# A change to a kernel

A Trainium2 kernel in Tile. Each change is traced through the code before it is run; then its result is given, and at the end why.

## The inputs

From the reference program:

~~~python
kernel_name = 'mk_gnn_ffn_d4_gnn_r16_d9afd5'
~~~

The reference program's inputs, by name, type and shape:

~~~text
x: float32 [625, 512]
src: int32 [20000]
dst: int32 [20000]
edge_type_32: int32 [20000]
edge_weight: float32 [20000]
edge_weight1: float32 [20000, 1]
L0_gnn_weight: float32 [8, 512, 512]
L0_gnn_bias: float32 [512]
L0_ffn_Wg: float32 [512, 16]
L0_ffn_bg: float32 [16]
L0_ffn_We: float32 [16, 512, 512]
L0_ffn_be: float32 [16, 512]
L1_gnn_W_conv: float32 [512, 128]
L1_gnn_b_conv: float32 [128]
L1_gnn_W_lin: float32 [128, 512]
L1_gnn_b_lin: float32 [512]
L1_ffn_gate_weight: float32 [1, 512, 8]
L1_ffn_experts: float32 [8, 512, 512]
L2_gnn_bases: float32 [8, 512, 512]
L2_gnn_w_comp: float32 [32, 8]
L2_gnn_h_bias: float32 [512]
L2_ffn_W_ih: float32 [4, 2048, 512]
L2_ffn_W_hh: float32 [4, 2048, 512]
L2_ffn_b_ih: float32 [4, 2048]
L2_ffn_b_hh: float32 [4, 2048]
L2_ffn_W_sel: float32 [4, 1536]
L2_ffn_b_sel: float32 [4]
L3_gnn_W1: float32 [512, 1024]
L3_gnn_att_src1: float32 [4, 256]
L3_gnn_att_dst1: float32 [4, 256]
L3_gnn_b1: float32 [1024]
L3_gnn_W2: float32 [1024, 1024]
L3_gnn_att_src2: float32 [4, 256]
L3_gnn_att_dst2: float32 [4, 256]
L3_gnn_b2: float32 [1024]
L3_gnn_fcW: float32 [1024, 512]
L3_gnn_fcb: float32 [512]
L3_ffn_r_w1: float32 [512, 128]
L3_ffn_r_b1: float32 [128]
L3_ffn_r_w2: float32 [128, 3]
L3_ffn_r_b2: float32 [3]
L3_ffn_wq0: float32 [512, 512]
L3_ffn_wk0: float32 [512, 512]
L3_ffn_wv0: float32 [512, 512]
L3_ffn_wo0: float32 [512, 512]
L3_ffn_wq1: float32 [512, 512]
L3_ffn_wk1: float32 [512, 256]
L3_ffn_wv1: float32 [512, 256]
L3_ffn_wo1: float32 [512, 512]
L3_ffn_wq2: float32 [512, 512]
L3_ffn_wk2: float32 [512, 64]
L3_ffn_wv2: float32 [512, 64]
L3_ffn_wo2: float32 [512, 512]
~~~

## The kernel

This version passes the check below. Parts that the changes do not touch are left out, as marked.

~~~python
from contextlib import ExitStack
import concourse.bass as bass
import concourse.tile as tile
from concourse import mybir
from concourse._compat import with_exitstack
from concourse.masks import make_identity
F32 = mybir.dt.float32
F16 = mybir.dt.float16
BF16 = mybir.dt.bfloat16
I32 = mybir.dt.int32
U32 = mybir.dt.uint32
AF = mybir.ActivationFunctionType
ALU = mybir.AluOpType
AX = mybir.AxisListType
PSUM = bass.MemoryType.PSUM
DRAM = bass.MemoryType.DRAM
N = 625
D = 512
E = 20000
P = 125
NT = N // P
DC = D // 128
EC = E // P
SPLIT = ((0, 512), (512, N))
class _Kernel:
    def __init__(self, tc, a, out):
        self.tc, self.nc, self.a, self.out = tc, tc.nc, a, out
    def row_bcast(self, ap, n, parts=P):
        return bass.AP(tensor=ap.tensor, offset=ap.offset, ap=[[0, parts], [1, n]])
    def layer_norm(self, pool):
        nc, x = self.nc, self.x
        st = pool.tile([P, NT, 6], F32, name="ln_st")
        mv = pool.tile([P, NT, 2], F32, name="ln_mv")
        rs = pool.tile([P, NT], F32, name="ln_rs")
        xn = pool.tile([P, NT, D], F32, name="ln_x")
# ... lines 36 to 46 left out
    def transpose_nodes(self, src, dst, psum):
        nc = self.nc
        for t in range(NT):
            ps = psum.tile([128, DC, P], F32, name="tr_ps")
            for c in range(DC):
                nc.tensor.transpose(ps[:, c, :], src[:, t, c * 128 : (c + 1) * 128], self.ident[:P, :P])
            nc.vector.tensor_copy(dst[:, :, t * P : (t + 1) * P], ps)
    def setup(self, ctx):
        tc, nc, a = self.tc, self.nc, self.a
        const = self.const = ctx.enter_context(tc.tile_pool(name="const", bufs=1))
        self.dram = ctx.enter_context(tc.tile_pool(name="dram", bufs=1, space=DRAM))
        self.x = const.tile([P, NT, D], F32, name="x")
        nc.sync.dma_start(self.x, a["x"].rearrange("(t p) c -> p t c", p=P))
        self.ident = const.tile([128, 128], F32, name="ident")
        make_identity(nc, self.ident)
        self.eps = const.tile([P, 1], F32, name="eps")
        nc.vector.memset(self.eps, 1e-5)
        self.ones = const.tile([128, 128], F32, name="ones")
        nc.vector.memset(self.ones, 1.0)
        self.iota = const.tile([P, N], F16, name="iota")
        nc.gpsimd.iota(self.iota, pattern=[[1, N]], base=0, channel_multiplier=0,
                       allow_small_or_imprecise_dtypes=True)
        self.node = const.tile([P, NT], F32, name="node")
        nc.gpsimd.iota(self.node, pattern=[[P, NT]], base=0, channel_multiplier=1,
                       allow_small_or_imprecise_dtypes=True)
        self.graph()
    def graph(self):
        tc, nc, a, const = self.tc, self.nc, self.a, self.const
        self.src_i = const.tile([P, EC], I32, name="src_i")
        f = {n: const.tile([P, EC], F32, name=n) for n in ("src", "dst", "type", "ew", "ew1")}
        self.src, self.dst, self.type, self.ew, self.ew1 = f.values()
        self.codes = const.tile([1, EC + 1], I32, name="codes")
        self.count = const.tile([P, NT, N], F32, name="count")
        self.deg_w = const.tile([P, NT], F32, name="deg_w")
        HI = EC - 128
        parts = ((0, 128), (128, HI))
        with tc.tile_pool(name="edges", bufs=1) as pool, tc.tile_pool(
            name="edges_ps", bufs=1, space=PSUM
        ) as psum:
            for i, (name, key) in enumerate((("dst", "dst"), ("src", "src"), ("ew", "edge_weight"),
                                             ("ew1", "edge_weight1"), ("type", "edge_type_32"))):
                integer = name in ("dst", "src", "type")
                ps = psum.tile([P, EC], F32, name=f"{name}_ps")
                if name == "dst":
                    code_ps = psum.tile([1, EC], F32, name="code_ps")
                for at, rows in parts:
                    raw = pool.tile([rows, P], I32 if integer else F32, name=f"{name}_raw{at}")
# ... lines 94 to 97 left out
                    if integer:
                        rf = pool.tile([rows, P], F32, name=f"{name}_rf{at}")
                        nc.vector.tensor_copy(rf, raw)
                    nc.tensor.transpose(ps[:, at : at + rows], rf, self.ident[:rows, :rows])
                    if name == "dst":
                        ends = pool.tile([rows, 2], F32, name=f"ends{at}")
                        tile_of = pool.tile([rows, 2], F32, name=f"tile_of{at}")
                        code = pool.tile([rows, 1], F32, name=f"code{at}")
# ... lines 106 to 123 left out
        with tc.tile_pool(name="graph", bufs=1) as pool, tc.tile_pool(
            name="graph_ps", bufs=1, space=PSUM
        ) as psum:
            w3 = pool.tile([P, EC, 3], BF16, name="w3")
            rest = pool.tile([P, EC], F32, name="w_rest")
# ... lines 129 to 133 left out
            main = [psum.tile([P, 512], F32, name=f"cnt{t}") for t in range(NT)]
            side = [psum.tile([P, 512], F32, name=f"cnt_side{i}") for i in range(2)]
# ... lines 136 to 138 left out
            s1 = pool.tile([P, NS, 640], BF16, name="src_1h")
            d1 = pool.tile([P, NS, N], BF16, name="dst_1h")
            s_dve, s_act, s_out = (tc.alloc_semaphore("graph_" + n) for n in ("dve", "act", "out"))
            DVE, ACT = nc.vector, nc.scalar
            def passes(slot, t):
                lhs = d1[:, slot, t * P : (t + 1) * P]
                yield lhs, s1[:, slot, :512], main[t]
                yield lhs, s1[:, slot, 512 : 512 + W3], tail[t]
# ... lines 147 to 163 left out
    def chunks(self, slots, ready, passes, s_out):
        tc, nc = self.tc, self.nc
        PE = nc.tensor
# ... lines 167 to 208 left out
    def gather_sum(self, table, width, index, weight, finish):
        tc, nc = self.tc, self.nc
        with tc.tile_pool(name="gather", bufs=6) as gp, tc.tile_pool(
            name="wonehot", bufs=4
        ) as oh, tc.tile_pool(name="gather_ps", bufs=1, space=PSUM) as psum:
            acc = [psum.tile([P, 512], F32, name=f"acc{t}") for t in range(NT)]
            for c in range(EC):
                m = gp.tile([P, width], F32, name="msg")
# ... lines 217 to 220 left out
                w1 = oh.tile([P, N], F32, name="dst_w")
# ... lines 222 to 228 left out
    def bias_row(self, pool, key, name="bias"):
        b = pool.tile([P, D], F32, name=name)
        self.nc.sync.dma_start(b, self.row_bcast(self.a[key], D))
        return b
    def inv_sqrt(self, pool, deg, name):
        nc = self.nc
        shape = list(deg.shape)
        r = pool.tile(shape, F32, name=name)
        pos = pool.tile(shape, F32, name=name + "_pos")
        nc.vector.tensor_scalar(r, deg, 1e-30, None, op0=ALU.max)
        nc.scalar.activation(r, r, AF.Sqrt)
        nc.vector.reciprocal(r, r)
        nc.vector.tensor_scalar(pos, deg, 0.0, None, op0=ALU.is_gt)
        nc.vector.tensor_mul(r, r, pos)
        return r
    def store(self):
        self.nc.sync.dma_start(self.out.rearrange("(t p) c -> p t c", p=P), self.x)
    def l0_gnn(self):
        tc, nc, a, x = self.tc, self.nc, self.a, self.x
        K = 8
        with ExitStack() as ctx:
            pool = ctx.enter_context(tc.tile_pool(name="ch", bufs=1))
            wp = ctx.enter_context(tc.tile_pool(name="ch_w", bufs=2))
            tp = ctx.enter_context(tc.tile_pool(name="ch_t", bufs=3))
            xn = self.layer_norm(pool)
            bias = self.bias_row(pool, "L0_gnn_bias")
            lap = pool.tile([P, NT, N], F32, name="lap")
            with tc.tile_pool(name="ch_deg", bufs=1) as dp, tc.tile_pool(
                name="ch_deg_ps", bufs=1, space=PSUM
            ) as psum:
                col = psum.tile([P, NT], F32, name="deg_col")
                row = psum.tile([P, 1024], F32, name="deg_row")
# ... lines 261 to 276 left out
            psum = ctx.enter_context(tc.tile_pool(name="ch_ps", bufs=1, space=PSUM))
            acc = [psum.tile([P, D], F32, name=f"ch_acc{t}") for t in range(NT)]
            prev, cur = None, xn
            for k in range(K):
                w = wp.tile([128, DC, D], F32, name="ch_wk")
                nc.sync.dma_start(w, a["L0_gnn_weight"][k].rearrange("(c p) o -> p c o", p=128))
                if k:
                    nxt = tp.tile([P, NT, D], F32, name="ch_x")
                    for t in range(NT):
                        ps = psum.tile([P, D], F32, name="ch_l", bufs=2)
# ... lines 287 to 296 left out
                xT = wp.tile([128, DC, N], F32, name="ch_xT")
                for t in range(NT):
                    ps = psum.tile([128, DC, P], F32, name="ch_tr")
# ... lines 300 to 310 left out
    def l0_ffn(self):
        tc, nc, a, x = self.tc, self.nc, self.a, self.x
        NE = 16
        with tc.tile_pool(name="sw", bufs=1) as pool, tc.tile_pool(
            name="sw_ps", bufs=2, space=PSUM
        ) as psum, tc.tile_pool(name="sw_ps1", bufs=1, space=PSUM) as ps1:
            wg = pool.tile([128, DC, NE], F32, name="wg")
            nc.sync.dma_start(wg, a["L0_ffn_Wg"].rearrange("(c p) e -> p c e", p=128))
            bg = pool.tile([1, NE], F32, name="bg")
            nc.sync.dma_start(bg, a["L0_ffn_bg"].rearrange("(o e) -> o e", o=1))
            xn = self.layer_norm(pool)
            mean = pool.tile([128, DC], F32, name="mean")
            pm = ps1.tile([128, DC], F32, name="mean_ps")
# ... lines 324 to 328 left out
            pl = ps1.tile([1, NE], F32, name="gate_ps")
            for c in range(DC):
                nc.tensor.matmul(pl, mean[:, c : c + 1], wg[:, c, :], start=c == 0, stop=c == DC - 1)
            sc = pool.tile([1, NE], F32, name="scores")
            st = pool.tile([1, 4], F32, name="sm")
# ... lines 334 to 338 left out
            mx = pool.tile([1, 8], F32, name="mx")
            ix = pool.tile([1, 8], U32, name="ix")
            nc.vector.max_with_indices(mx, ix, sc)
            e = nc.sync.value_load(ix[0:1, 0:1], min_val=0, max_val=NE - 1)
            w = pool.tile([128, DC, D], F32, name="we")
# ... lines 344 to 346 left out
            b = pool.tile([1, D], F32, name="be")
            nc.sync.dma_start(b, a["L0_ffn_be"][bass.ds(e, 1), :])
            pg = ps1.tile([P, 1], F32, name="gate_col")
            nc.tensor.matmul(pg, self.ones[:1, :P], mx[:, 0:1], start=True, stop=True)
            gate = pool.tile([P, 1], F32, name="gate")
            nc.vector.tensor_copy(gate, pg)
            xT = pool.tile([128, DC, N], F32, name="xT")
            self.transpose_nodes(xn, xT, psum)
            for t in range(NT):
                ps = psum.tile([P, D], F32, name="y_ps")
# ... lines 357 to 362 left out
    def l1_gnn(self):
        tc, nc, a, x = self.tc, self.nc, self.a, self.x
        H = 128
        with tc.tile_pool(name="gc", bufs=1) as pool:
            wc = pool.tile([128, DC, H], F32, name="wc")
            nc.sync.dma_start(wc, a["L1_gnn_W_conv"].rearrange("(c p) h -> p c h", p=128))
            wl = pool.tile([H, D], F32, name="wl")
            nc.sync.dma_start(wl, a["L1_gnn_W_lin"])
            bc = pool.tile([P, H], F32, name="bc")
            nc.sync.dma_start(bc, self.row_bcast(a["L1_gnn_b_conv"], H))
            bias = self.bias_row(pool, "L1_gnn_b_lin")
            table = self.dram.tile([N, H], F32, name="conv_table")
            xn = self.layer_norm(pool)
            deg = pool.tile([P, NT], F32, name="deg")
            nc.vector.tensor_scalar_add(deg, self.deg_w, 1.0)
            dinv = self.inv_sqrt(pool, deg, "dinv")
            h = pool.tile([P, NT, H], F32, name="h")
            agg = pool.tile([P, NT, H], F32, name="agg")
            with tc.tile_pool(name="gc_ps", bufs=2, space=PSUM) as psum:
                xT = pool.tile([128, DC, N], F32, name="xT")
                self.transpose_nodes(xn, xT, psum)
                for t in range(NT):
                    ps = psum.tile([P, H], F32, name="h_ps")
# ... lines 386 to 390 left out
            def finish(t, ps):
                nc.vector.tensor_add(agg[:, t, :], ps, h[:, t, :])
                nc.vector.scalar_tensor_tensor(agg[:, t, :], agg[:, t, :], dinv[:, t : t + 1], bc,
                                               op0=ALU.mult, op1=ALU.add)
            self.gather_sum(table, H, self.src_i, self.ew, finish)
            with tc.tile_pool(name="gc_ps2", bufs=2, space=PSUM) as psum, tc.tile_pool(
                name="gc2", bufs=2
            ) as p2:
                for t in range(NT):
                    pt = psum.tile([H, P], F32, name="aggT_ps")
                    nc.tensor.transpose(pt, agg[:, t, :], self.ident[:P, :P])
                    aT = p2.tile([H, P], F32, name="aggT")
                    nc.scalar.copy(aT, pt)
                    ps = psum.tile([P, D], F32, name="lin_ps")
# ... lines 405 to 407 left out
    def l1_ffn(self):
        tc, nc, a, x = self.tc, self.nc, self.a, self.x
        NE, ITERS = 8, 8
        M = N // NE
        self.rel = ExitStack()
        bpool = self.rel.enter_context(tc.tile_pool(name="bases", bufs=1))
        self.bases = bpool.tile([128, 8, DC, D], F32, name="bases")
        for b in range(8):
            nc.scalar.dma_start(self.bases[:, b], a["L2_gnn_bases"][b].rearrange("(c p) o -> p c o", p=128))
        with ExitStack() as ctx:
            pool = ctx.enter_context(tc.tile_pool(name="ec", bufs=1))
            p2 = ctx.enter_context(tc.tile_pool(name="ec2", bufs=2))
            psum = ctx.enter_context(tc.tile_pool(name="ec_ps", bufs=2, space=PSUM))
            gw = pool.tile([128, DC, NE], F32, name="gw")
            nc.sync.dma_start(gw, a["L1_ffn_gate_weight"].rearrange("h (c p) e -> p (h c) e", p=128))
            xn = self.layer_norm(pool)
            xT = pool.tile([128, DC, N], F32, name="xT")
            self.transpose_nodes(xn, xT, psum)
            g = pool.tile([P, NT, NE], F32, name="gates")
            for t in range(NT):
                ps = psum.tile([P, NE], F32, name="small_ps")
# ... lines 429 to 432 left out
            for _ in range(ITERS):
                ps = psum.tile([P, NE], F32, name="small_ps")
                for t in range(NT):
                    nc.tensor.matmul(ps, self.ones[:P, :P], g[:, t, :], start=t == 0, stop=t == NT - 1)
                rc = p2.tile([P, NE], F32, name="rc")
                nc.vector.reciprocal(rc, ps)
                nc.vector.tensor_mul(g, g, rc[:, None, :].to_broadcast([P, NT, NE]))
                rr = p2.tile([P, NT], F32, name="rr")
# ... lines 441 to 443 left out
            before = pool.tile([P, NT, N], BF16, name="before")
# ... lines 445 to 447 left out
            gt = pool.tile([P, NT, NE], F32, name="greater")
            eq = pool.tile([P, NT, NE], F32, name="equal")
            scratch = pool.tile([P, N], BF16, name="scratch")
            for e in range(NE):
                pr = psum.tile([P, 1024], F32, name="row_ps", bufs=1)
# ... lines 453 to 456 left out
                row = p2.tile([P, N], F32, name="row")
# ... lines 458 to 466 left out
            sel = pool.tile([P, NT, NE], F32, name="sel")
            nc.vector.tensor_scalar(sel, gt, float(M), None, op0=ALU.is_lt)
            free = pool.tile([P, NT, NE], F32, name="free")
# ... lines 470 to 474 left out
            for e in range(NE):
                w = p2.tile([128, DC, D], F32, name="expert")
                nc.sync.dma_start(w, a["L1_ffn_experts"][e].rearrange("(c p) o -> p c o", p=128))
                for t in range(NT):
                    ps = psum.tile([P, D], F32, name="y_ps")
# ... lines 480 to 484 left out
    def l2_gnn(self):
        tc, nc, a, x = self.tc, self.nc, self.a, self.x
        R, NB = 32, 8
        table = self.dram.tile([N * R, D], F32, name="rel_table")
        with self.rel as ctx:
            bases = self.bases
            pool = ctx.enter_context(tc.tile_pool(name="rg", bufs=1))
            p2 = ctx.enter_context(tc.tile_pool(name="rg2", bufs=2))
            p3 = ctx.enter_context(tc.tile_pool(name="rg3", bufs=3))
            comb = pool.tile([128, 128], F32, name="comb")
# ... lines 495 to 501 left out
            xT = pool.tile([128, DC, N], F32, name="xT")
            with tc.tile_pool(name="rg_ln", bufs=1) as lp, tc.tile_pool(
# ... lines 504 to 506 left out
            with tc.tile_pool(name="rg_psb", bufs=2, space=PSUM) as psb, tc.tile_pool(
                name="rg_psc", bufs=3, space=PSUM
            ) as psc:
                def products(lo):
                    hi = min(lo + 128, N)
                    y = p2.tile([128, NB, D], F32, name="by_basis")
                    for b in range(NB):
                        ps = psb.tile([128, D], F32, name="y_ps")
# ... lines 515 to 521 left out
                    yt = p2.tile([128, 8, D], F32, name="node_basis")
# ... lines 523 to 526 left out
                def relations(lo, y):
                    for n in range(lo, min(lo + 128, N), 16):
                        m = min(16, N - n)
                        yt = y[:, (n - lo) // 16]
                        h = p3.tile([128, 4, D], F32, name="h_rel")
                        for half in range(2):
                            if 8 * half >= m:
                                break
                            ps = psc.tile([128, 2, D], F32, name="h_ps")
# ... lines 536 to 560 left out
        wpool = self.cell.enter_context(tc.tile_pool(name="whh", bufs=1))
        self.whh = {s: wpool.tile([128, DC, DC, D], F32, name=f"whh{s}") for s in range(4)}
        with tc.tile_pool(name="rs", bufs=1) as pool:
            bias = self.bias_row(pool, "L2_gnn_h_bias")
            row = pool.tile([P, EC], F32, name="row_f")
            idx = pool.tile([P, EC], I32, name="row_i")
# ... lines 567 to 570 left out
            with tc.tile_pool(name="rel_in", bufs=1) as sp, tc.tile_pool(
                name="rel_ps", bufs=1, space=PSUM
            ) as psum:
                NS = 6
                acc = [psum.tile([P, D], F32, name=f"acc{t}") for t in range(NT)]
                for ps in acc:
                    nc.vector.memset(ps, 0.0)
                msg = sp.tile([P, NS, D], F32, name="msg")
                d1 = sp.tile([P, NS, N], F32, name="dst_w")
                s_dve, s_out, s_whh = (tc.alloc_semaphore("rel_" + n) for n in ("dve", "out", "whh"))
                s_msg = [tc.alloc_semaphore(f"rel_msg{i}") for i in range(NS)]
                def passes(slot, t):
                    yield d1[:, slot, t * P : (t + 1) * P], msg[:, slot, :], acc[t]
# ... lines 584 to 606 left out
    def load_set(self, s, blocks=slice(0, DC)):
        w = self.whh[s]
        return [
            self.nc.sync.dma_start(
                w[32 * j : 32 * j + 32, blocks].rearrange("n b j g -> n b (j g)"),
                self.a["L2_ffn_W_hh"][s, j].rearrange("(b n) g -> n b g", n=32)[:, blocks],
            )
            for j in range(DC)
        ]
    def l2_ffn(self):
        tc, nc, a, x = self.tc, self.nc, self.a, self.x
        S, ROW, LG = 4, 2058, 5
        with self.cell as ctx:
            gxp = self.dram.tile([N, DC, 3, ROW], BF16, name="gxp")
            bias3 = self.dram.tile([3, 4 * S * D], BF16, name="bias3")
            wl = ctx.enter_context(tc.tile_pool(name="cell_wl", bufs=1)).tile([128, 2, DC, S], F32, name="wl")
            wt = a["L2_ffn_W_sel"]
            for v in range(2):
                for j in range(DC):
                    nc.gpsimd.dma_start(
                        wl[32 * j : 32 * j + 32, v],
                        bass.AP(tensor=wt.tensor, offset=wt.offset + ((1 - v) * D + j * 128) * S,
                                ap=[[S, 32], [32 * S, DC], [1, S]]),
                    )
            with ExitStack() as gin:
                pool = gin.enter_context(tc.tile_pool(name="gin", bufs=1))
                p2 = gin.enter_context(tc.tile_pool(name="gin2", bufs=2))
                def summands(out, value, rest):
                    nc.scalar.copy(out(0), value)
                    nc.vector.tensor_sub(rest, value, out(0))
                    nc.scalar.copy(out(1), rest)
                    nc.vector.tensor_sub(out(2), rest, out(1))
                wih = a["L2_ffn_W_ih"].rearrange("(k p) (q c) -> p q k c", p=128, q=2)
                last = self.whh[S - 1].rearrange("p (i q) k n -> p i q k n", i=2)
                def load(c):
                    w = last[:, c % 2]
                    for q in range(2):
                        nc.scalar.dma_start(w[:, q], wih[:, q, :, c * D : (c + 1) * D])
                    return w
                w = load(0)
                F = 4 * S * D // 128
                bb = pool.tile([128, 2, F], F32, name="bb")
                for i, key in enumerate(("L2_ffn_b_ih", "L2_ffn_b_hh")):
                    nc.sync.dma_start(bb[:, i], a[key].rearrange("(p f) -> p f", f=F))
                b3 = pool.tile([128, 3, F], BF16, name="b3")
# ... lines 652 to 654 left out
                ones3 = pool.tile([3, P], BF16, name="ones3")
                nc.vector.memset(ones3, 1.0)
                wsel = pool.tile([128, 3, DC, S], F32, name="wsel")
# ... lines 658 to 661 left out
                wsb = pool.tile([128, 2, DC, S], BF16, name="wsb")
                identb = pool.tile([128, 128], BF16, name="identb")
                nc.vector.tensor_copy(identb, self.ident)
                bsel = pool.tile([P, S], F32, name="bsel")
                nc.gpsimd.dma_start(bsel, self.row_bcast(a["L2_ffn_b_sel"], S))
                xT = pool.tile([128, DC, N + 1], F32, name="xT")
                nc.vector.memset(xT[:, :, N:], 0.0)
                xls = pool.tile([P, NT, S, 2, LG], F32, name="xls")
                with tc.tile_pool(name="gin_ln", bufs=1) as lp, tc.tile_pool(
                    name="gin_tr", bufs=2, space=PSUM
                ) as psum:
                    self.transpose_nodes(self.layer_norm(lp), xT, psum)
                    for t in range(NT):
                        ps = psum.tile([P, S], F32, name="xl_ps")
# ... lines 676 to 678 left out
                        nc.vector.tensor_add(xls[:, t, 0, 0, :S], ps, bsel)
                nc.vector.tensor_copy(wsb, wsel[:, :2])
                for j in range(1, S):
                    nc.vector.tensor_copy(xls[:, :, j, 0, :S], xls[:, :, 0, 0, :S])
                nc.vector.memset(xls[:, :, :, 0, S:], -1e30)
                mark = pool.tile([P, NT], F32, name="mark")
                nc.vector.tensor_scalar(mark, self.node, float(N - 1), 2e30, op0=ALU.is_equal, op1=ALU.mult)
                nc.vector.tensor_scalar_add(xls[:, :, :, 1, S], mark[:, :, None].to_broadcast([P, NT, S]), -1e30)
                guess_ps = gin.enter_context(tc.tile_pool(name="gin_g", bufs=1, space=PSUM))
                nxt_ps = guess_ps.tile([P, NT, S, S], F32, name="next")
                nc.vector.memset(nxt_ps, 0.0)
                for t in range(NT):
                    for k in range(DC):
                        nc.tensor.matmul(nxt_ps[:, t], xT[:, k, t * P + 1 : (t + 1) * P + 1],
                                         wsel[:, 2, k, None, :].to_broadcast([128, S, S]),
                                         start=False, stop=False, skip_group_check=True)
                queue = []
                def cell_alone(ps, c, t):
                    g = ps.rearrange("p q (s g n) -> p q s g n", s=2, g=2)
                    sg = p2.tile([P, 2, 2, 128], BF16, name="sg")
                    th = p2.tile([P, 2, 128], BF16, name="th")
                    ch = p2.tile([P, 2, 2, 128], BF16, name="ch")
                    nc.scalar.activation(sg, g[:, :, :, 0, :], AF.Sigmoid)
                    nc.scalar.activation(th, g[:, 1, :, 1, :], AF.Tanh)
                    nc.vector.tensor_mul(ch[:, 1], sg[:, 0], th)
                    nc.scalar.activation(th, ch[:, 1], AF.Tanh)
                    nc.vector.tensor_mul(ch[:, 0], sg[:, 1], th)
                    return [ch, c, t]
                def turn(item):
                    ch, c, t = item
                    pt = guess_ps.tile([128, 2, 2, 128], BF16, name="ch_ps")
                    for v in range(2):
                        for i in range(2):
                            nc.tensor.transpose(pt[:, v, i, :P], ch[:, v, i, :], identb[:P, :P])
                    chT = p2.tile([128, 2, 2, P], BF16, name="chT")
                    nc.vector.tensor_copy(chT, pt[:, :, :, :P])
                    item[0] = chT
                def parts(item):
                    chT, c, t = item
                    for i in range(2):
                        for v in range(2):
                            nc.tensor.matmul(nxt_ps[:, t, c % 2 * 2 + i], chT[:, v, i, :], wsb[:, v, c // 2, :],
                                             start=False, stop=False, skip_group_check=True)
                psum = gin.enter_context(tc.tile_pool(name="gin_ps", bufs=3, space=PSUM))
                p3 = gin.enter_context(tc.tile_pool(name="gin3", bufs=3))
                for c in range(2 * DC):
                    b = p2.tile([3, 2, D], BF16, name="bih")
                    nc.scalar.dma_start(b, bias3.rearrange("s (q c) -> s q c", q=2)[:, :, c * D : (c + 1) * D])
                    nxt = load(c + 1) if c + 1 < 2 * DC else None
                    for t in range(NT):
                        ps = psum.tile([P, 2, D], F32, name="gx_ps")
# ... lines 730 to 739 left out
                        rest = p2.tile([P, 2, 2, 256], F32, name="rest", bufs=1)
                        o3 = p3.tile([P, 3, 2, 2, 256], BF16, name="gxo3")
                        summands(lambda q: o3[:, q].rearrange("p s q n -> p q s n"),
                                 ps.rearrange("p q (s n) -> p q s n", n=256), rest)
                        at = c % 2 * 2 * D
                        nc.sync.dma_start(gxp[t * P : (t + 1) * P, c // 2, :, at : at + 2 * D],
                                          o3.rearrange("p r s q n -> p r (s q n)"))
                    w = nxt
# ... lines 748 to 752 left out
                nc.vector.tensor_add(
                    xls[:, :, :, 1, :S], nxt_ps, bsel[:, None, None, :].to_broadcast([P, NT, S, S])
                )
                less = pool.tile([P, NT, S, 2, LG], F32, name="less")
                xl3 = pool.tile([P, 3, NT, S, 2, LG], BF16, name="xl3")
                summands(lambda q: xl3[:, q], xls, less)
                for t in range(NT):
                    for j in range(DC):
                        nc.sync.dma_start(gxp[t * P : (t + 1) * P, j, :, 4 * D :],
                                          xl3[:, :, t, j].rearrange("p q g k -> p q (g k)"))
            hist = self.recurrence(ctx, wl, gxp)
            psum = ctx.enter_context(tc.tile_pool(name="hb_ps", bufs=2, space=PSUM))
            for t in range(NT):
                ps = psum.tile([P, DC, 128], F32, name="h_ps")
# ... lines 767 to 773 left out
    def recurrence(self, ctx, wl, gxp):
        tc, nc = self.tc, self.nc
        S, ROW, LG = 4, 2058, 5
        PE, DVE, ACT, SP = nc.tensor, nc.vector, nc.scalar, nc.sync
        st = ctx.enter_context(tc.tile_pool(name="cell", bufs=1))
        psum = ctx.enter_context(tc.tile_pool(name="cell_ps", bufs=1, space=PSUM))
        f = lambda name, *shape: st.tile([128, *shape], F32, name=name)
        sd, gc, cc = f("sd", 2, DC, 2), f("gc", DC, 2), f("cc", DC, 2)
        so, tcn, h, pa = f("so", DC), f("tcn", DC), f("h", DC), f("pa", LG)
        tif, tg, to = f("tif", 256), f("tg", 128), f("to", 128)
        lm = f("lm", S, 2, DC)
        hist = f("hist", N, DC)
        mx = st.tile([2, 8], F32, name="mx")
        ix = st.tile([2, 8], U32, name="ix")
        gs = st.tile([128, ROW], BF16, name="gs")
        pick = st.tile([128, 128], BF16, name="pick")
        hot = st.tile([128, D], BF16, name="hot")
        quarter = f("quarter", DC)
        three = st.tile([128, 1 + S, 2], BF16, name="three")
        half = f("half", 2)
        IF = psum.tile([128, D], F32, name="gate_if")
        G = psum.tile([128, D], F32, name="gate_g")
        O = psum.tile([128, D], F32, name="gate_o")
        lg = psum.tile([2, D], F32, name="logits")
        idle = psum.tile([128, D], F32, name="idle")
        nc.vector.tensor_reduce(
            quarter, self.ident[:, : 3 * DC].rearrange("p (j q) -> p j q", q=3), axis=AX.X, op=ALU.add
        )
        nc.vector.tensor_copy(
            pick.rearrange("p (j r) -> p j r", r=32), quarter[:, :, None].to_broadcast([128, DC, 32])
        )
        nc.vector.memset(three, 0.0)
        nc.vector.tensor_copy(three[:, 0, 0:1], quarter[:, 0:1])
        nc.vector.tensor_copy(three[:, 1:, 1], quarter)
        nc.vector.memset(half, 0.5)
        nc.vector.memset(half[:, 0:1], 1.0)
        nc.vector.memset(pa, 0.0)
        nc.vector.memset(gs, 0.0)
        nc.vector.memset(hot, 1.0)
        for z in (sd, gc, cc):
            nc.vector.memset(z, 0.0)
        nc.vector.memset(lg[:, :8], -3.0e38)
        c = cc[:, :, 1]
        sem = lambda n: tc.alloc_semaphore("cell_" + n)
        s_gx, s_free, s_if, s_g, s_o, s_lg, s_act, s_v, s_c, s_h, s_m, s_pa, s_ix = (
            sem(n) for n in "gx free if g o lg act v c h m pa ix".split()
        )
        banks = ((IF, 0, 256, s_if), (G, 384, D, s_g), (O, 256, 384, s_o))
        def after(ins, s, value):
            return ins.wait_op(s, value, "sem-ge")
        def inputs(s, last):
            for out, lo, hi, done in banks:
                m = PE.matmul(out[:, : hi - lo], pick, gs[:, s * D + lo : s * D + hi],
                              start=True, stop=last, skip_group_check=True)
                yield m, done
        def state(s, bank):
            out, lo, hi, done = bank
            for b in range(DC):
                for j in range(DC):
                    yield PE.matmul(out[32 * j : 32 * j + 32, : hi - lo],
                                    h[:, b : b + 1].to_broadcast([128, 32]),
                                    self.whh[s][:, b, j, lo:hi], start=False, stop=b == DC - 1,
                                    skip_group_check=True)
        def busy(n, cols):
            for _ in range(n):
                PE.matmul(idle[:, :cols], hot[:, :128], hot[:, :cols], start=True, stop=True)
        def block0(t):
            return t.rearrange("p (b r) -> p b r", r=32)[:, :, 0]
        with tc.tile_critical():
# ... lines 843 to 872 left out
            with part("guess"):
                less(2, "guess01", "guess23")
            with part("guess01"):
                less(1, "guess0", "guess1")
            with part("guess23"):
                less(3, "guess2", "guess3+")
            with part("guess3+"):
                less(4, "guess3", "end")
            for s in range(S):
                with part(f"guess{s}"):
                    after(PE.matmul(lg[:, :LG], three[:, 0], gs[:, S * D : S * D + LG], start=True, stop=False),
                          s_gx, rows)
                    PE.matmul(lg[:, :LG], three[:, 1 + s], gs[:, S * D + LG :], start=False, stop=False)
                    for i, (m, _) in enumerate(inputs(s, False)):
                        if i == 0:
                            after(m, s_v, acts)
                    busy(1, 384)
                    for i, m in enumerate(state(s, banks[0])):
                        if i == 0:
                            after(m, s_h, step)
                        if i == DC - 1:
                            after(PE.matmul(lg[:, :LG], half, pa, start=False, stop=True),
                                  s_pa, step).then_inc(s_lg)
                    after(PE.reg_add(tries, tries, 1), s_ix, picks)
# ... lines 897 to 921 left out
            for t in range(N):
# ... lines 923 to 942 left out
                if t < N - 1:
                    after(DVE.max(mx, lg[:, :8]), s_lg, t + 1).then_inc(s_ix)
                    after(DVE.max_index(ix, mx, lg[:, :8]), s_ix, 2 * t + 1).then_inc(s_ix)
            for t in range(N):
                d = SP.dma_start(gs[: 3 * DC, :], gxp[t].rearrange("j q g -> (j q) g"))
# ... lines 948 to 951 left out
    def l3_gnn(self):
        tc, nc, a, x = self.tc, self.nc, self.a, self.x
        HEADS, HID = 4, 256
        HC = HEADS * HID
        with ExitStack() as ctx:
            pool = ctx.enter_context(tc.tile_pool(name="ga", bufs=1))
            p2 = ctx.enter_context(tc.tile_pool(name="ga2", bufs=2))
            xn = self.layer_norm(pool)
            cnt = pool.tile([P, NT, N], F32, name="cnt_loops")
            neg = pool.tile([P, NT, N], F32, name="neg")
# ... lines 962 to 966 left out
            fT = pool.tile([128, HC // 128, N], F32, name="fT")
            with tc.tile_pool(name="ga_tr", bufs=2, space=PSUM) as psum:
                self.transpose_nodes(xn, fT[:, :DC, :], psum)
            def layer(n, kc):
                h = pool.tile([P, NT, HC], F32, name="h")
                att = pool.tile([P, 2, HC], F32, name="att")
                nc.sync.dma_start(att[:, 0, :], self.row_bcast(a[f"L3_gnn_att_src{n}"], HC))
                nc.sync.dma_start(att[:, 1, :], self.row_bcast(a[f"L3_gnn_att_dst{n}"], HC))
                b = pool.tile([128, HC // 128], F32, name="b")
                nc.sync.dma_start(b, a[f"L3_gnn_b{n}"].rearrange("(c p) -> p c", p=128))
                al = pool.tile([P, 2, HEADS, NT], F32, name="al")
                scr = pool.tile([P, HID], F32, name="scr")
                wsrc = a[f"L3_gnn_W{n}"].rearrange("(c p) o -> p c o", p=128)
                with tc.tile_pool(name="ga_h", bufs=2, space=PSUM) as psum:
                    for lo in range(0, HC, 512):
                        w = p2.tile([128, 8, 512], F32, name="w")
                        nc.sync.dma_start(w[:, :kc], wsrc[:, :, lo : lo + 512])
                        for t in range(NT):
                            ps = psum.tile([P, 512], F32, name="h_ps")
# ... lines 986 to 997 left out
                with tc.tile_pool(name="ga_ps", bufs=2, space=PSUM) as psum:
                    for hd in range(HEADS):
                        attention(h, al, b, hd, psum)
            def attention(h, al, b, hd, psum):
                pr = psum.tile([P, 1024], F32, name="blk_ps")
# ... lines 1003 to 1007 left out
                row = p2.tile([P, N], F32, name="row")
                nc.scalar.copy(row[:, : 4 * P], pr[:, : 4 * P])
                nc.scalar.copy(row[:, 4 * P :], pr[:, 512 : 512 + P])
                m = p2.tile([P, NT], F32, name="m")
                sm = p2.tile([P, NT], F32, name="sm")
                ad = al[:, 1, hd, :]
                pT = p2.tile([P, NT, N], F32, name="pT", bufs=1)
                z = p2.tile([P, NT, N], F32, name="z", bufs=1)
# ... lines 1016 to 1032 left out
                for c in range(HID // 128):
                    cc = hd * (HID // 128) + c
                    ps = psum.tile([128, 1024], F32, name="o_ps")
# ... lines 1036 to 1043 left out
            with tc.tile_pool(name="ga_fc", bufs=2, space=PSUM) as psum:
                w = p2.tile([128, 8, 512], F32, name="w")
                nc.sync.dma_start(w, a["L3_gnn_fcW"].rearrange("(c p) o -> p c o", p=128))
                for t in range(NT):
                    ps = psum.tile([P, D], F32, name="fc_ps")
# ... lines 1049 to 1053 left out
    def transpose_square(self, src, dst, t, psum):
        nc = self.nc
        ps = psum.tile([P, 1024], F32, name="blk_ps")
        for k in range(NT):
            o = k * P if k < 4 else 512
            nc.tensor.transpose(ps[:, o : o + P], src[:, k * P : (k + 1) * P], self.ident[:P, :P])
        ts = slice(t * P, (t + 1) * P)
        nc.scalar.copy(dst[:, :4, ts], ps[:, : 4 * P].rearrange("p (k q) -> p k q", q=P))
        nc.vector.tensor_copy(dst[:, 4, ts], ps[:, 512 : 512 + P])
    def l3_ffn(self):
        tc, nc, a, x = self.tc, self.nc, self.a, self.x
        HEADS, DK, NO, RH = 8, 64, 3, 128
        with ExitStack() as ctx:
            pool = ctx.enter_context(tc.tile_pool(name="at", bufs=1))
            p2 = ctx.enter_context(tc.tile_pool(name="at2", bufs=2))
            r1 = pool.tile([128, DC, RH], F32, name="r1")
            nc.sync.dma_start(r1, a["L3_ffn_r_w1"].rearrange("(c p) h -> p c h", p=128))
            rb1 = pool.tile([RH, 1], F32, name="rb1")
            nc.sync.dma_start(rb1, a["L3_ffn_r_b1"].rearrange("(p o) -> p o", o=1))
            r2 = pool.tile([RH, NO], F32, name="r2")
            nc.sync.dma_start(r2, a["L3_ffn_r_w2"])
            rb2 = pool.tile([1, NO], F32, name="rb2")
            nc.sync.dma_start(rb2, a["L3_ffn_r_b2"].rearrange("(o e) -> o e", o=1))
            xn = self.layer_norm(pool)
            xT = pool.tile([128, DC, N], F32, name="xT")
            mean = pool.tile([128, DC], F32, name="mean")
            hid = pool.tile([RH, 1], F32, name="hid")
            sc = pool.tile([1, 8], F32, name="scores")
            st = pool.tile([1, 4], F32, name="sm")
            mx = pool.tile([1, 8], F32, name="mx")
            ix = pool.tile([1, 8], U32, name="ix")
            with tc.tile_pool(name="at_ps0", bufs=1, space=PSUM) as ps1:
                self.transpose_nodes(xn, xT, ps1)
                pm = ps1.tile([128, DC], F32, name="mean_ps")
# ... lines 1088 to 1092 left out
                ph = ps1.tile([RH, 1], F32, name="hid_ps")
# ... lines 1094 to 1096 left out
                pl = ps1.tile([1, NO], F32, name="lg_ps")
# ... lines 1098 to 1108 left out
            for name in ("wq", "wk", "wv", "wo"):
                w = pool.tile([128, DC, D], F32, name=name)
# ... lines 1111 to 1115 left out
            qT = pool.tile([128, DC, N], F32, name="qT")
            kT = pool.tile([128, DC, N], F32, name="kT")
            v = pool.tile([P, NT, D], F32, name="v")
            oT = pool.tile([128, DC, N], F32, name="oT")
            psum = ctx.enter_context(tc.tile_pool(name="at_ps", bufs=2, space=PSUM))
            for dst, w in ((qT, wq), (kT, wk)):
                for m in range(DC):
                    ps = psum.tile([128, 1024], F32, name="big_ps")
# ... lines 1124 to 1128 left out
            for t in range(NT):
                ps = psum.tile([P, 1024], F32, name="big_ps")
# ... lines 1131 to 1135 left out
            for hd in range(HEADS):
                rows, m = slice((hd % 2) * DK, (hd % 2 + 1) * DK), hd // 2
                pT = p2.tile([P, NT, N], F32, name="pT")
                for t in range(NT):
                    ps = psum.tile([P, 1024], F32, name="big_ps")
# ... lines 1141 to 1143 left out
                    sm = p2.tile([P, 4], F32, name="smx")
                    nc.vector.tensor_reduce(sm[:, 0:1], ps[:, :N], axis=AX.X, op=ALU.max)
                    nc.vector.tensor_scalar_mul(sm[:, 1:2], sm[:, 0:1], -scale)
                    p = p2.tile([P, N], F32, name="p")
# ... lines 1148 to 1152 left out
                ps = psum.tile([128, 1024], F32, name="big_ps")
# ... lines 1154 to 1158 left out
            for t in range(NT):
                ps = psum.tile([P, 1024], F32, name="big_ps")
# ... lines 1161 to 1164 left out
_STAGES = ("l0_gnn", "l0_ffn", "l1_gnn", "l1_ffn", "l2_gnn", "l2_ffn", "l3_gnn", "l3_ffn")
@with_exitstack
def kernel_body(ctx: ExitStack, tc, a, out):
    k = _Kernel(tc, a, out)
    k.setup(ctx)
    for stage in _STAGES:
        getattr(k, stage)()
    k.store()
# ... lines 1173 to 1195 left out
def kernel(**inputs):
# ... lines 1197 to 1200 left out
    for name, v in _layouts(inputs).items():
        arrays[f"in_{name}"] = v
        aps[name] = nc.dram_tensor(
            f"in_{name}", v.shape, mybir.dt.from_np(v.dtype), kind="ExternalInput"
        ).ap()
    out = nc.dram_tensor("out", (N, D), F32, kind="ExternalOutput").ap()
# ... lines 1207 to 1211 left out
~~~

## The check

Each version is built for the chip and then run in the instruction-level simulator with its race detector on. The run must end, and the outputs must be finite and agree with the reference within bounds. A version can fail by a data race, a semaphore race, a deadlock, NaN or inf, wrong values, a read of memory that it has not written, or a refusal by the build. The simulator fills memory that was never written with NaN and refuses most reads of bytes that still belong to an earlier tile. Tile gives a tile its slot at its first write; tiles of one tag take their slots in the order in which the code first writes them, while other ready work may be reordered; a deadlock over slots is found when the kernel is built.

## Change 1, to the kernel above

~~~diff
--- before.py
+++ after.py
@@ -69,6 +69,12 @@
         self.node = const.tile([P, NT], F32, name="node")
         nc.gpsimd.iota(self.node, pattern=[[P, NT]], base=0, channel_multiplier=1,
                        allow_small_or_imprecise_dtypes=True)
+        self.gxp = self.dram.tile([N, DC, 3, 2074], BF16, name="gxp")
+        zero = const.tile([P, DC - 1, 3, 26], BF16, name="zero")
+        nc.gpsimd.memset(zero, 0.0)
+        for t in range(NT):
+            for j in range(1, DC):
+                nc.gpsimd.dma_start(self.gxp[t * P : (t + 1) * P, j, :, 2048:], zero[:, j - 1])
         self.graph()
     def graph(self):
         tc, nc, a, const = self.tc, self.nc, self.a, self.const
@@ -615,9 +621,9 @@
         ]
     def l2_ffn(self):
         tc, nc, a, x = self.tc, self.nc, self.a, self.x
-        S, ROW, LG = 4, 2058, 5
+        S, ROW, LG = 4, 2074, 5
         with self.cell as ctx:
-            gxp = self.dram.tile([N, DC, 3, ROW], BF16, name="gxp")
+            gxp = self.gxp
             bias3 = self.dram.tile([3, 4 * S * D], BF16, name="bias3")
             wl = ctx.enter_context(tc.tile_pool(name="cell_wl", bufs=1)).tile([128, 2, DC, S], F32, name="wl")
             wt = a["L2_ffn_W_sel"]
@@ -666,7 +672,7 @@
                 nc.gpsimd.dma_start(bsel, self.row_bcast(a["L2_ffn_b_sel"], S))
                 xT = pool.tile([128, DC, N + 1], F32, name="xT")
                 nc.vector.memset(xT[:, :, N:], 0.0)
-                xls = pool.tile([P, NT, S, 2, LG], F32, name="xls")
+                xls = pool.tile([P, NT, 1 + S, LG], F32, name="xls")
                 with tc.tile_pool(name="gin_ln", bufs=1) as lp, tc.tile_pool(
                     name="gin_tr", bufs=2, space=PSUM
                 ) as psum:
@@ -676,14 +682,12 @@
                         for k in range(DC):
                             nc.tensor.matmul(ps, xT[:, k, t * P : (t + 1) * P], wsel[:, 2, k, :],
                                              start=k == 0, stop=k == DC - 1)
-                        nc.vector.tensor_add(xls[:, t, 0, 0, :S], ps, bsel)
+                        nc.vector.tensor_add(xls[:, t, 0, :S], ps, bsel)
                 nc.vector.tensor_copy(wsb, wsel[:, :2])
-                for j in range(1, S):
-                    nc.vector.tensor_copy(xls[:, :, j, 0, :S], xls[:, :, 0, 0, :S])
-                nc.vector.memset(xls[:, :, :, 0, S:], -1e30)
+                nc.vector.memset(xls[:, :, 0, S:], -1e30)
                 mark = pool.tile([P, NT], F32, name="mark")
                 nc.vector.tensor_scalar(mark, self.node, float(N - 1), 2e30, op0=ALU.is_equal, op1=ALU.mult)
-                nc.vector.tensor_scalar_add(xls[:, :, :, 1, S], mark[:, :, None].to_broadcast([P, NT, S]), -1e30)
+                nc.vector.tensor_scalar_add(xls[:, :, 1:, S], mark[:, :, None].to_broadcast([P, NT, S]), -1e30)
                 guess_ps = gin.enter_context(tc.tile_pool(name="gin_g", bufs=1, space=PSUM))
                 nxt_ps = guess_ps.tile([P, NT, S, S], F32, name="next")
                 nc.vector.memset(nxt_ps, 0.0)
@@ -751,15 +755,13 @@
                 for item in queue:
                     parts(item)
                 nc.vector.tensor_add(
-                    xls[:, :, :, 1, :S], nxt_ps, bsel[:, None, None, :].to_broadcast([P, NT, S, S])
+                    xls[:, :, 1:, :S], nxt_ps, bsel[:, None, None, :].to_broadcast([P, NT, S, S])
                 )
-                less = pool.tile([P, NT, S, 2, LG], F32, name="less")
-                xl3 = pool.tile([P, 3, NT, S, 2, LG], BF16, name="xl3")
-                summands(lambda q: xl3[:, q], xls, less)
-                for t in range(NT):
-                    for j in range(DC):
-                        nc.sync.dma_start(gxp[t * P : (t + 1) * P, j, :, 4 * D :],
-                                          xl3[:, :, t, j].rearrange("p q g k -> p q (g k)"))
+                less = pool.tile([P, NT, 1 + S, LG], F32, name="less")
+                xl3 = pool.tile([P, 3, NT, (1 + S) * LG], BF16, name="xl3")
+                summands(lambda q: xl3[:, q], xls.rearrange("p t s k -> p t (s k)"), less.rearrange("p t s k -> p t (s k)"))
+                for t in range(NT):
+                    nc.sync.dma_start(gxp[t * P : (t + 1) * P, 0, :, 4 * D : 4 * D + (1 + S) * LG], xl3[:, :, t])
             hist = self.recurrence(ctx, wl, gxp)
             psum = ctx.enter_context(tc.tile_pool(name="hb_ps", bufs=2, space=PSUM))
             for t in range(NT):
@@ -773,7 +775,7 @@
                 )
     def recurrence(self, ctx, wl, gxp):
         tc, nc = self.tc, self.nc
-        S, ROW, LG = 4, 2058, 5
+        S, ROW, LG = 4, 2074, 5
         PE, DVE, ACT, SP = nc.tensor, nc.vector, nc.scalar, nc.sync
         st = ctx.enter_context(tc.tile_pool(name="cell", bufs=1))
         psum = ctx.enter_context(tc.tile_pool(name="cell_ps", bufs=1, space=PSUM))
@@ -789,7 +791,7 @@
         pick = st.tile([128, 128], BF16, name="pick")
         hot = st.tile([128, D], BF16, name="hot")
         quarter = f("quarter", DC)
-        three = st.tile([128, 1 + S, 2], BF16, name="three")
+        three = st.tile([128, 2, 2], BF16, name="three")
         half = f("half", 2)
         IF = psum.tile([128, D], F32, name="gate_if")
         G = psum.tile([128, D], F32, name="gate_g")
@@ -804,7 +806,7 @@
         )
         nc.vector.memset(three, 0.0)
         nc.vector.tensor_copy(three[:, 0, 0:1], quarter[:, 0:1])
-        nc.vector.tensor_copy(three[:, 1:, 1], quarter)
+        nc.vector.tensor_copy(three[:, 1, 1:], quarter[:, 0:1])
         nc.vector.memset(half, 0.5)
         nc.vector.memset(half[:, 0:1], 1.0)
         nc.vector.memset(pa, 0.0)
@@ -882,7 +884,8 @@
                 with part(f"guess{s}"):
                     after(PE.matmul(lg[:, :LG], three[:, 0], gs[:, S * D : S * D + LG], start=True, stop=False),
                           s_gx, rows)
-                    PE.matmul(lg[:, :LG], three[:, 1 + s], gs[:, S * D + LG :], start=False, stop=False)
+                    PE.matmul(lg[:, :LG], three[:, 1], gs[:, S * D + (1 + s) * LG : S * D + (2 + s) * LG],
+                              start=False, stop=False)
                     for i, (m, _) in enumerate(inputs(s, False)):
                         if i == 0:
                             after(m, s_v, acts)
~~~

### Trace

1. The diff, in order.
 - `setup`: DRAM tile `gxp` `[N, DC, 3, 2074]` moves here. A const tile `zero` `[125, 3, 3, 26]` BF16 is added with a GpSimd memset, and 5 × 3 GpSimd DMAs write columns 2048 onward for j = 1..3.
 - `l2_ffn`: ROW becomes 2074 and `gxp = self.gxp`. `xls` becomes `[P, NT, 5, 5]`, and its writes are re-indexed. `less` and `xl3` are reshaped. One store per t goes to j = 0, columns 2048 to 2072.
 - `recurrence`: ROW becomes 2074, which sizes `gs`. `three` becomes `[128, 2, 2]`, and its second fill is changed.
 - Guess matmul: the operands are `three[:, 1]` and `gs[:, S*D + (1+s)*LG : S*D + (2+s)*LG]`.

2. Is there space? `zero` takes 3·3·26·2 = 468 bytes per partition for the whole kernel, and `gs` grows by 32 bytes. The tightest printed stage is `gin`.
 - Const: x 10240, ident 512, ones 512, iota 1250, six edge arrays 3840, codes 644, count 12500 and small tiles, about 29.6 KB. `whh` adds 131072.
 - `gin`: xT 10016, gxo3 3·6144 = 18432, p2 about 15300, and small tiles. The total is about 207 KB against about 212,800 bytes.
 - In that pool `xls` falls from 800 to 500, `less` from 800 to 500 and `xl3` from 1200 to 750, which is 1050 bytes saved against 468 added. The stage shrinks.
 - `l2_gnn` holds bases 65536, by_basis 32768, node_basis 32768, h_rel 24576, xT 10000, the layer norm's `rg_ln` pool and const, about 206 KB, which leaves room. The slot count NS of `graph` is left out, so its total cannot be formed.

3. Are the new DMAs legal? The source `zero[:, j-1]` is `[125, 3, 26]`. The destination `gxp[t*P:(t+1)*P, j, :, 2048:]` is `[125, 3, 26]` with steps 24888, 2074 and 1. Dtypes match, the partition comes from dim 0, and the last dim is contiguous. There are 375 runs of 52 bytes, which is small. The memset on GpSimd targets SBUF, which is allowed. Tile orders the memset before the DMAs through `zero`.

4. Is the store of logits right in shape? `xl3[:, :, t]` is `[P, 3, 25]`. The destination columns 2048 : 2048 + 25 = 2073 give `[125, 3, 25]`. In `summands`, out(q) is `xl3[:, q]` = `[P, 5, 25]`, and the value and rest, rearranged to `p t (s k)`, have the same shape. It fits.

5. Are all 25 values of `xls` written?
 - s = 0: k 0..3 come from `tensor_add(xls[:, t, 0, :S], ps, bsel)` for each t, and k 4 from `memset(xls[:, :, 0, S:], -1e30)`.
 - s = 1..4: k 4 comes from the `mark` add, whose shape `[P, NT, 4]` matches the broadcast. k 0..3 come from `xls[:, :, 1:, :S]`, which is `[P, NT, 4, 4]`, the same as `nxt_ps`.
 Every element is present.

6. Does the guess matmul compute the same logits? `quarter[:, j]` is 1 on partitions 3j..3j+2. The old operand took rows 3s..3s+2 at columns 2053:2058, holding next-logits for guess s. The new one takes rows 0..2, since `three[:, 1, 1:]` is `quarter[:, 0:1]`.
 - s = 0: columns 2053:2058, which is `xls[..., 1, :]`.
 - s = 2: columns 2063:2068, which is `xls[..., 3, :]`.
 - s = 3: columns 2068:2073, which is `xls[..., 4, :]`.
 Output row 1 receives the next-logits and row 0 the first matmul's columns 2048:2053. `memset(three, 0.0)` covers the other column of each pair. The mapping is equal, and the output `[2, 5]` keeps its bank and flags.

7. Could zero weights meet NaN inside those matmuls? The contraction covers 128 partitions. Rows 12..127 of `gs` are zero from `nc.vector.memset(gs, 0.0)`. Rows 3..11 come from j = 1..3, whose columns 2048:2074 are zeroed in `setup`. Rows 0..2 hold finite values up to column 2072. The widest matmul read ends at 2073 exclusive. Gate matmuls read columns 0..2047, which are written by the `gxo3` stores with c//2 = 0..3 and `at` = 0 or 1024, each 1024 wide. No matmul printed meets an unwritten value.

8. Does the row load itself read only written bytes? The load is `SP.dma_start(gs[: 3 * DC, :], gxp[t].rearrange("j q g -> (j q) g"))`, and it takes all 2074 columns of all 12 rows.
 - Writers of columns 2048 to 2073 for j = 1..3: the `zero` DMAs, 26 columns, complete.
 - Writers for j = 0: the zero loop is `for j in range(1, DC)`, so it skips 0. The logit store ends at 4·512 + 25 = 2073 exclusive, which covers 2048..2072.
 - Column 2073 of j = 0 therefore has no writer for q = 0, 1, 2 in any printed line. The old row was 2048 + 2·5 = 2058, filled exactly.
 At t = 0 the DMA reads gxp[0, 0, q, 2073], byte offset 4146 of a 4148-byte row, for three rows. The same holds at t = 312 and t = 624. The bytes are never-written DRAM, filled with NaN, and they are bound for `gs[0:3, 2073]` over the memset zero.

9. Might a left-out line write that column? The parts left out of `l2_ffn` and `recurrence` were written for a row of 2058 and are not touched by the diff. The old layout had nothing at 2073 to write, so an unseen writer is implausible. The read is by DMA only, and no printed engine operand takes the column onward. The outputs would stay finite if a DMA copy of unwritten bytes were tolerated. The check lists a read of memory not written as a failure by itself.

10. Is the early zero write ordered against the load? Both name the tile `self.gxp`. The skill page on DMA says the completion semaphore is the ordering that counts, and Tile makes that wait for DRAM tiles it tracks. The 15 writes are issued in `setup`, and their bytes are disjoint from those of every later store. The critical section reads the same tile, whose sync stores carry the same kind of dependency. No race is found.

11. Semaphores: the replaced PE matmul has no wait or increment of its own. The first guess matmul keeps `s_gx, rows`, and the closing one keeps `s_pa, step` and `then_inc(s_lg)`. The removed DVE copies and j = 1..3 stores carried only Tile's own dependencies. Counts are unchanged.

12. Weighing: shapes, mapping, space and order hold. The one fault is the pad column 2073 of j = 0, read on every schedule by the first row load of the recurrence and never written. If the load is refused, it is refused at t = 0. A stop labelled NaN is the neighbouring form, and a pass remains possible because the value is never consumed. The forecast is a read of unwritten memory.

Verdict before the run: it reads memory that it has not written, or goes out of bounds (chance of passing: 36 in 100).

### Result

The version produced NaN or inf.

~~~text
NonfiniteError: gxp_75 has 3 nan elements, 0.012054001928640309%
~~~

## Trying a fix

Step 8 found it: the message's 3 elements are column 2073 of `gxp` at j = 0, q = 0, 1, 2, and 3 of one row load's 12·2074 = 24888 elements is 0.012054 percent. Ending rows at 2073 removes the column, which nothing printed needs.

~~~diff
--- before.py
+++ after.py
@@ -70,6 +70,6 @@
         nc.gpsimd.iota(self.node, pattern=[[P, NT]], base=0, channel_multiplier=1,
                        allow_small_or_imprecise_dtypes=True)
-        self.gxp = self.dram.tile([N, DC, 3, 2074], BF16, name="gxp")
-        zero = const.tile([P, DC - 1, 3, 26], BF16, name="zero")
+        self.gxp = self.dram.tile([N, DC, 3, 2073], BF16, name="gxp")
+        zero = const.tile([P, DC - 1, 3, 25], BF16, name="zero")
         nc.gpsimd.memset(zero, 0.0)
         for t in range(NT):
@@ -622,5 +622,5 @@
     def l2_ffn(self):
         tc, nc, a, x = self.tc, self.nc, self.a, self.x
-        S, ROW, LG = 4, 2074, 5
+        S, ROW, LG = 4, 2073, 5
         with self.cell as ctx:
             gxp = self.gxp
@@ -776,5 +776,5 @@
     def recurrence(self, ctx, wl, gxp):
         tc, nc = self.tc, self.nc
-        S, ROW, LG = 4, 2074, 5
+        S, ROW, LG = 4, 2073, 5
         PE, DVE, ACT, SP = nc.tensor, nc.vector, nc.scalar, nc.sync
         st = ctx.enter_context(tc.tile_pool(name="cell", bufs=1))
~~~

Columns 2048 to 2072 are now the whole tail: the logit store fills them at j = 0 and the 25-wide zero DMAs at j = 1 to 3. The last guess matmul ends at 2073, inside `gs`. Space shrinks and no semaphore count moves. The odd row length keeps every BF16 address even. The remaining risk is a later fault in the recurrence, or a left-out line that relied on the old layout, which the stop at the load would have hidden. Chance of passing: 86 in 100.

The patched version passed the check.

The run confirms that column 2073 was the fault and that the check finds no further one behind it; the patched version was not run on a chip. The patch cures it, because the row load no longer covers a byte without a writer, and adds no order. The three hunks ran together. It gives up the spare column and the row length of 2074. A zero write of that column at j = 0 would be another place for the cure.

## Why change 1 failed

The deciding rule comes from the check: memory never written holds NaN, and here a DMA source holding it is stopped as nonfinite, whether or not an engine uses the value. In the passing kernel 2048 + 2·5 = 2058 filled the row.

On a chip (not run) the stray value would land in `gs[0:3, 2073]`. Gate operands end at 2048, and the last logit operand, `gs[:, S*D + (1 + s) * LG : S*D + (2 + s) * LG]` at s = 3, ends at 4·512 + 5·5 = 2073, exclusive. No printed operand takes column 2073, so only the checker objects.

The trace in hindsight. Step 8 decided it, and it holds.

The trace forecast a refused read of unwritten memory, while the run reported NaN; step 12 had named that only as "the neighbouring form". Step 9's doubt, whether "a DMA copy of unwritten bytes were tolerated", is settled: the check stops on it. Step 9 also guessed that "an unseen writer is implausible"; the NaN elements bear it out.

The patched version passed, so the shapes, mapping and order that steps 3 to 7, 10 and 11 accepted hid no second fault that the check finds.

To carry over. When a DRAM row is widened and its tail is filled by separate stores, add up each store's last column against the row length for every j, because a load of the whole row also reads padding that no matmul uses.
